# A change to a kernel

A Trainium2 kernel in Tile for eight cores. Each change is traced through the code before it is run; then its result is given, and at the end why.

## The inputs

From the reference program:

~~~python
kernel_name = 'mk_decoder_postln_d1_seqx_r8_1d619e'
~~~

The reference program's inputs, by name, type and shape, before any split over the cores:

~~~text
x: bfloat16 [4, 256, 128]
ctx_1024: bfloat16 [4, 256, 128]
L0_attn_w_qkv: bfloat16 [128, 384]
L0_attn_b_qkv: bfloat16 [384]
L0_attn_w_out: bfloat16 [128, 128]
L0_attn_b_out: bfloat16 [128]
L0_xattn_Wq: bfloat16 [128, 128]
L0_xattn_bq: bfloat16 [128]
L0_xattn_Wk: bfloat16 [128, 128]
L0_xattn_bk: bfloat16 [128]
L0_xattn_Wv: bfloat16 [128, 128]
L0_xattn_bv: bfloat16 [128]
L0_xattn_Wo: bfloat16 [128, 128]
L0_xattn_bo: bfloat16 [128]
L0_ffn_router_w: bfloat16 [16, 128]
L0_ffn_gate_up_w: bfloat16 [16, 128, 256]
L0_ffn_down_w: bfloat16 [16, 128, 128]
L0_ffn_shared_gate_w: bfloat16 [256, 128]
L0_ffn_shared_up_w: bfloat16 [256, 128]
L0_ffn_shared_down_w: bfloat16 [128, 256]
~~~

## The kernel

This version passes the check below.

~~~python
import ml_dtypes
import numpy as np
import concourse.bass as bass
from concourse import mybir
AF = mybir.ActivationFunctionType
ALU = mybir.AluOpType
AX = mybir.AxisListType
dt = mybir.dt
F32, F16, BF16 = dt.float32, dt.float16, dt.bfloat16
SHIFT = 6.5
NEG = -30000.0
R8 = 8 ** -0.5
DEN_LO, DEN_HI = 2e-3, 6e4
PMAX = 0x7B80
SMAX = (SHIFT + float(np.log(61440.0))) / R8
def input_shard_spec():
    return {
        "x": (("core_a", "core_b"), None, None),
        "ctx_1024": (("core_a", "core_b"), None, None),
    }
def _tables():
    p = np.arange(128)
    eye = np.eye(128)
    perm = np.zeros((128, 128))
    perm[p ^ 4, p] = 1.0
    k, q = np.arange(64)[:, None], np.arange(64)[None, :]
    nb = np.zeros((128, 2, 64))
    nb[:64, 0] = np.where(k <= q, 0.0, NEG)
    nb[:64, 1] = np.where(q <= k, 0.0, NEG)
    ii = np.zeros((128, 128))
    ii[:64] = np.concatenate([np.eye(64), np.eye(64)], 1)
    hm = (p[:, None] // 8 % 4 == np.arange(4)[None, :]).astype(np.float32)
    inv = 1.0 / 10000.0 ** (2.0 * (p % 4).astype(np.float32) / 8.0)
    ang = inv[:, None] * np.arange(256, dtype=np.float32)[None, :]
    cos, sin = np.cos(ang), np.sin(ang) * np.where(p % 8 < 4, -1.0, 1.0)[:, None]
    f = lambda *a: np.concatenate(a, 1).astype(np.float16)
    b = lambda *a: np.concatenate(a, 1).astype(ml_dtypes.bfloat16).view(np.float16)
    ch = np.concatenate([hm.view(np.float16), f(hm)], 1)
    return ch, np.concatenate([f(eye, nb.reshape(128, 128), ii), b(perm)], 1), f(cos, sin)
def kernel(tc, ins, outs):
    nc = tc.nc
    out = outs[0][:, :, :]
    ins = {k: v[tuple(slice(None) for _ in v.shape)] for k, v in ins.items()}
    with tc.sbuf_pool(name="sb", bufs=1) as sb, tc.psum_pool(name="ps", bufs=1) as ps:
        every = sb.tile([128, 1024], BF16, name="every")
        with tc.manual_schedule():
            body = _Body(tc, nc, ins, sb, ps, every)
            mine = body.run()
        with tc.If(body.flag < 4096):
            body.safe()
        with tc.collective(replica_groups=[list(range(8))], shared_outs=[every[:]], sems=1) as cc:
            (recv,) = cc.sems
            cc.remote_dma_broadcast_einops(every[:], mine[:], remote_sem=recv, repeat="R (a b) f -> S (R a) (b f)", sizes={"b": 8})
            cc.wait_inc(recv, 16, acquire=[every[:]])
        nc.sync.dma_start(out=out.rearrange("b s f -> (b s f)").rearrange("(p k) -> p k", p=128), in_=every[:])
class _Body:
    def __init__(self, tc, nc, ins, sb, ps, every):
        self.tc, self.nc, self.ins, self.sb, self.ps, self.every = tc, nc, ins, sb, ps, every
        self.sfx = ""
    def T(self, shape, dtype, name):
        return self.sb.tile(shape, dtype, name=name + self.sfx)
    def M(self, shape=(128, 512), dtype=F32):
        return self.ps.tile(list(shape), dtype, name="m", tag="m", bufs=2)
    def D(self, shape=(128, 2, 512), dtype=F32):
        return self.ps.tile(list(shape), dtype, name="D", tag="D", bufs=3)
    def warm(self, ap, n):
        for _ in range(n):
            w = ap.shape[-1]
            rhs = self.wz[:].unsqueeze(1).broadcast_to([128, w // 128, 128])
            self.nc.tensor.matmul(ap.rearrange("p (a b) -> p a b", b=128), lhsT=self.wz[:], rhs=rhs, start=True, stop=True)
    def clamp(self, p):
        p = p.bitcast(dt.int16)
        self.nc.vector.tensor_scalar(out=p, in0=p, scalar1=PMAX, scalar2=None, op0=ALU.min)
    def attn_out(self, po, rc, pt, between=lambda: None):
        DVE, PE = self.nc.vector, self.nc.tensor
        DVE.reciprocal(out=rc, in_=po[:, :, 8])
        on = self.T([128, 16, 8], F16, "on")
        DVE.tensor_tensor(out=on[:], in0=po[:, :, 0:8], in1=rc.unsqueeze(2).broadcast_to([128, 16, 8]), op=ALU.mult)
        between()
        PE.transpose(pt[:], on[:].rearrange("p h d -> p (h d)"), self.id16)
        oT = self.T([128, 128], F16, "oT")
        DVE.tensor_copy(out=oT[:], in_=pt[:])
        return oT
    def rstd(self, py):
        ACT, PE = self.nc.scalar, self.nc.tensor
        sq = self.T([128, 128], F16, "sq")
        ACT.activation(sq[:], py[:, 0], AF.Square, scale=128 ** -0.5)
        PE.matmul(py[:, 1], lhsT=self.onesm[:], rhs=sq[:], start=True, stop=True)
        lr = self.T([128, 2, 128], F32, "lr")
        ACT.activation(lr[:, 0], py[:, 1], AF.Ln, bias=1e-5)
        ACT.activation(lr[:, 1], lr[:, 0], AF.Exp, scale=-0.5)
        return lr[:, 1]
    def run(self):
        nc, ins, T, M, D = self.nc, self.ins, self.T, self.M, self.D
        PE, ACT, DVE, POOL, SP = nc.tensor, nc.scalar, nc.vector, nc.gpsimd, nc.sync
        chnp, c1np, c2np = _tables()
        chd = nc.inline_tensor(chnp, name="tab_ch")
        c1d = nc.inline_tensor(c1np, name="tab_c1")
        c2d = nc.inline_tensor(c2np, name="tab_c2")
        xo = T([128, 2, 128], BF16, "xo")
        ch = T([128, 12], F16, "ch")
        c1 = T([128, 512], F16, "c1")
        wqkv = T([128, 384], BF16, "wqkv")
        bqkv = T([128, 384], BF16, "bqkv")
        ctx = T([128, 2, 128], BF16, "ctx")
        wx = T([128, 4, 128], BF16, "wx")
        c2 = self.c2 = T([128, 2, 256], F16, "c2")
        wout = T([128, 128], BF16, "wout")
        bx = T([128, 5, 128], BF16, "bx")
        rw = T([16, 128], BF16, "rw")
        sgu = T([128, 2, 2, 128], BF16, "sgu")
        sd = T([128, 2, 128], BF16, "sd")
        gu = self.gu = T([128, 16, 256], BF16, "gu")
        dw = self.dw = T([128, 16, 128], BF16, "dw")
        def row(k):
            return ins[k].rearrange("(o e) -> o e", o=1)
        own = self.own = T([128, 128], F16, "own")
        DVE.memset(own[:], 0.0)
        DVE.memset(bqkv[:], 0.0)
        SP.dma_start(out=xo[:], in_=ins["x"][0].rearrange("(p t) d -> p t d", t=2))
        ACT.dma_start(out=wqkv[:], in_=ins["L0_attn_w_qkv"])
        SP.dma_start(out=bqkv[0:1, :], in_=row("L0_attn_b_qkv"))
        SP.dma_start(out=ch[:], in_=chd[:])
        SP.dma_start(out=ctx[:], in_=ins["ctx_1024"][0].rearrange("(t p) d -> p t d", p=128))
        SP.dma_start(out=c1[:], in_=c1d[:])
        SP.dma_start(out=wx[:, 0, :], in_=ins["L0_xattn_Wk"])
        SP.dma_start(out=c2[:].rearrange("p a b -> p (a b)"), in_=c2d[:])
        SP.dma_start(out=wout[:], in_=ins["L0_attn_w_out"])
        SP.dma_start(out=wx[:, 2, :], in_=ins["L0_xattn_Wq"])
        SP.dma_start(out=wx[:, 1, :], in_=ins["L0_xattn_Wv"])
        SP.dma_start(out=wx[:, 3, :], in_=ins["L0_xattn_Wo"])
        SP.dma_start(out=sgu[:, 0], in_=ins["L0_ffn_shared_gate_w"].rearrange("(t p) d -> p t d", p=128))
        SP.dma_start(out=sgu[:, 1], in_=ins["L0_ffn_shared_up_w"].rearrange("(t p) d -> p t d", p=128))
        SP.dma_start(out=sd[:], in_=ins["L0_ffn_shared_down_w"].rearrange("c (t s) -> c t s", t=2))
        SP.dma_start(out=rw[:], in_=ins["L0_ffn_router_w"])
        for a, b in ((0, 6), (6, 11), (11, 16)):
            SP.dma_start(out=gu[:, a:b], in_=ins["L0_ffn_gate_up_w"][a:b].rearrange("e d h -> d e h"))
        for g in range(4):
            SP.dma_start(out=dw[:, 4 * g:4 * g + 4], in_=ins["L0_ffn_down_w"][4 * g:4 * g + 4].rearrange("e h c -> h e c"))
        hmf = ch[:, 0:8].bitcast(F32)
        hm = ch[:, 8:12]
        id16 = self.id16 = c1[:, 0:128]
        ii = self.ii = c1[0:64, 256:384]
        pm = c1[:, 384:512].bitcast(BF16)
        ACT.preload_act_table_set("natural_log_exp_and_others")
        wz = self.wz = T([128, 128], BF16, "wz")
        DVE.memset(wz[:], 0.0)
        ones = self.ones = T([128, 256], BF16, "ones")
        DVE.memset(ones[:], 1.0)
        DVE.memset(bx[:], 0.0)
        bp = T([128, 2, 16, 2, 4], BF16, "bp")
        DVE.memset(bp[:], 0.0)
        half = self.half = DVE.snap(DVE.partition_id() % 2)
        v9 = self.v9 = T([128, 16, 9], F16, "v9")
        vn = self.vn = T([128, 4, 2, 2, 9], F16, "vn")
        pN = self.pN = T([128, 4, 2, 128], F16, "pN")
        cv9 = self.cv9 = T([128, 2, 16, 9], F16, "cv9")
        DVE.memset(v9[:], 1.0)
        DVE.memset(vn[:], 0.0)
        for c in range(2):
            DVE.memset(vn[64 * c:64 * c + 64, :, :, c, 8], 1.0)
        onesm = self.onesm = T([128, 128], F16, "onesm")
        DVE.memset(onesm[:], 1.0)
        floor = self.floor = T([128, 16, 9], BF16, "floor")
        DVE.memset(floor[:], 0.0)
        DVE.memset(floor[:, :, 8], 1e-30)
        ib = self.ib = T([128, 128], BF16, "ib")
        POOL.memset(ib[:], 1.0)
        POOL.affine_select(out=own[0:64], in_=own[0:64], compare_op=ALU.is_ge, fill=NEG, base=64, pattern=[[-1, 128]], channel_multiplier=1)
        POOL.affine_select(out=own[64:128], in_=own[64:128], compare_op=ALU.is_ge, fill=NEG, base=0, pattern=[[1, 128]], channel_multiplier=-1)
        POOL.affine_select(out=ib[:], in_=ib[:], compare_op=ALU.is_equal, fill=0.0, base=0, pattern=[[-1, 128]], channel_multiplier=1)
        rows = ["L0_xattn_bk", "L0_attn_b_out", "L0_xattn_bq", "L0_xattn_bv", "L0_xattn_bo"]
        for n in (0, 2, 1, 4):
            POOL.dma_start(out=bx[0:1, n, :], in_=row(rows[n]))
        POOL.memset(pN[:], 0.0)
        poff = POOL.snap(POOL.partition_id() % 2 * 64)
        nbm = self.nbm = T([64, 64], F16, "nbm")
        POOL.tensor_copy(out=nbm[:], in_=c1[0:64, bass.ds(poff + 128, 64)])
        for n, b in enumerate((0, 2)):
            b4 = bx[0:1, b, :].rearrange("p (h a d) -> p h a d", h=16, a=2)
            POOL.tensor_copy(out=bp[0:1, n, :, 0, :], in_=b4[:, :, 1, :])
            POOL.tensor_copy(out=bp[0:1, n, :, 1, :], in_=b4[:, :, 0, :])
        POOL.dma_start(out=bx[0:1, 3, :], in_=row(rows[3]))
        POOL.memset(cv9[:], 1.0)
        bkp = bp[:, 0].rearrange("p h a d -> p (h a d)")
        bqp = bp[:, 1].rearrange("p h a d -> p (h a d)")
        rec = self.rec = T([128, 32], F32, "rec")
        aoff = self.aoff = ACT.snap(64 - ACT.partition_id() % 2 * 64)
        pkk = D((128, 512))
        sO = [D(), D()]
        def own_mask(j, n):
            PE.matmul(sO[j // 2][:, j % 2, 256 * n:256 * n + 256].rearrange("p (i q) -> p i q", i=2), lhsT=ib[:],
                      rhs=own[:].unsqueeze(1).broadcast_to([128, 2, 128]), start=(n == 0), stop=False)
        self.warm(pkk[:, 0:512], 1)
        self.warm(pkk[:, 0:256], 1)
        for m in range(4):
            own_mask(m // 2, m % 2)
        pxt = M((128, 256), BF16)
        for t in range(2):
            PE.transpose(pxt[:, 128 * t:128 * t + 128], xo[:, t, :], ib[:])
        for m in range(4, 6):
            own_mask(m // 2, m % 2)
        pq = M((128, 128))
        PE.matmul(pq[:], lhsT=bqkv[:, 0:128], rhs=ones[:, 0:128], start=True, stop=False)
        xT = self.xT = T([128, 256], BF16, "xT")
        tok = pxt[:].rearrange("p (t q) -> p q t", t=2)
        DVE.tensor_copy(out=xT[:, 0:128].rearrange("p (q t) -> p q t", t=2), in_=tok[:, bass.ds(half * 64, 64)])
        DVE.tensor_copy(out=xT[:, 128:256].rearrange("p (a q t) -> p a q t", a=2, t=2),
                        in_=tok[:, bass.ds(64 - half * 32, 32)].unsqueeze(1).broadcast_to([128, 2, 32, 2]))
        PE.matmul(pq[:], lhsT=wqkv[:, 0:128], rhs=xT[:, 0:128], start=False, stop=True)
        PE.matmul(pkk[:, 0:192], lhsT=bqkv[:, 128:256], rhs=ones[:, 0:192], start=True, stop=False)
        PE.matmul(pkk[:, 0:128], lhsT=wqkv[:, 128:256], rhs=xT[:, 0:128], start=False, stop=False)
        PE.matmul(pkk[:, 128:192], lhsT=wqkv[:, 128:256], rhs=xT[:, 128:192], start=False, stop=True)
        for m in range(6, 8):
            own_mask(m // 2, m % 2)
        qbd = self.qbd = T([128, 4, 128], F16, "qbd")
        kT = self.kT = T([128, 192], F16, "kT")
        qbn = self.qbn = T([128, 4, 64], F16, "qbn")
        for n in range(2):
            DVE.tensor_tensor(out=qbd[:, 2 * n:2 * n + 2], in0=pq[:].unsqueeze(1).broadcast_to([128, 2, 128]),
                              in1=hm[:, 2 * n:2 * n + 2].unsqueeze(2).broadcast_to([128, 2, 128]), op=ALU.mult)
        DVE.tensor_copy(out=qbn[:], in_=qbd[:, :, bass.ds(64 - half * 64, 64)])
        ACT.activation(kT[:], pkk[:, 0:192], AF.Copy)
        pv2 = M((128, 512))
        pv = pv2[:, 0:256].rearrange("p (a b) -> p a b", a=2)
        for n in range(2):
            for j in range(4):
                r = slice(32 * j, 32 * j + 32)
                PE.matmul(sO[j // 2][:, j % 2, 256 * n:256 * n + 256].rearrange("p (i q) -> p i q", i=2), lhsT=kT[r, 0:128],
                          rhs=qbd[r, 2 * n:2 * n + 2], start=False, stop=(n == 1))
        pO = T([128, 4, 4, 128], F16, "pO")
        sN = [D(), None]
        def nb_scores(t):
            for u in range(2):
                PE.matmul(sN[t][:, u, 0:128].rearrange("p (i q) -> p i q", i=2), lhsT=ii,
                          rhs=nbm[:].unsqueeze(1).broadcast_to([64, 2, 64]), start=True, stop=False)
            for c in range(2):
                for u in range(2):
                    j = 2 * t + u
                    r = slice(32 * j, 32 * j + 32)
                    PE.matmul(sN[t][64 * c:64 * c + 64, u, 0:128].rearrange("p (i q) -> p i q", i=2), lhsT=kT[r, 128:192],
                              rhs=qbn[r, 2 * c:2 * c + 2, :], start=False, stop=True)
        for t in range(2):
            ACT.activation(pO[:, 2 * t:2 * t + 2].rearrange("p j i q -> p j (i q)"), sO[t][:], AF.Exp, scale=R8, bias=-SHIFT)
        pcw = M((128, 4, 128), BF16)
        for t in range(2):
            PE.transpose(pcw[:, t, :], ctx[:, t, :], ib[:])
        for n in range(2):
            PE.transpose(pcw[:, 2 + n, :], wx[:, 0, :], (ib[:], pm)[n])
        for n in range(2):
            PE.matmul(pv[:, n, :], lhsT=xT[:, 128 * n:128 * n + 128], rhs=wqkv[:, 256:384], start=(n == 0), stop=False)
        for n in range(2):
            PE.matmul(pv[:, n, :], lhsT=ones[:, 0:128], rhs=bqkv[:, 256:384], start=False, stop=False)
        pcol = pv2[:, 256:260]
        for n, r in enumerate((bx[:, 1, :], bx[:, 4, :], bx[:, 2, :], bqp)):
            PE.matmul(pcol[:, n:n + 1], lhsT=r, rhs=ones[:, 0:1], start=False, stop=(n == 3))
        nb_scores(0)
        cm = self.cm = T([128, 128], F16, "cm")
        DVE.tensor_scalar(out=cm[:], in0=id16, scalar1=1.0 / 128, scalar2=None, op0=ALU.subtract)
        cw = self.cw = T([128, 8, 128], BF16, "cw")
        DVE.tensor_copy(out=cw[:, 0:4], in_=pcw[:])
        DVE.tensor_copy(out=v9[:, :, 0:8], in_=pv[:, 0].rearrange("p (h d) -> p h d", d=8))
        for c in range(2):
            DVE.tensor_copy(out=vn[64 * c:64 * c + 64, :, :, c, 0:8],
                            in_=pv[64 * c:64 * c + 64, 1].rearrange("p (j c i d) -> p j c i d", j=4, c=2, i=2)[:, :, c])
        bcol = self.bcol = T([128, 4], F32, "bcol")
        DVE.tensor_copy(out=bcol[:], in_=pcol)
        self.clamp(pO[:, 0:2])
        sN[1] = D()
        nb_scores(1)
        cT = cw[:, 0:2].rearrange("p a b -> p (a b)")
        pk = M((128, 2, 256))
        PE.matmul(pk[:, 0, :], lhsT=bx[:, 0, :], rhs=ones[:], start=True, stop=False)
        PE.matmul(pk[:, 1, :], lhsT=bkp, rhs=ones[:], start=False, stop=False)
        PE.matmul(pk[:, 0, :], lhsT=cw[:, 2, :], rhs=cT, start=False, stop=False)
        PE.matmul(pk[:, 1, :], lhsT=cw[:, 3, :], rhs=cT, start=False, stop=True)
        kcs = T([128, 2, 256], F16, "kcs")
        self.clamp(pO[:, 2:4])
        kbd = self.kbd = T([128, 4, 256], F16, "kbd")
        bcl = self.bcl = T([128, 2], BF16, "bcl")
        POOL.tensor_copy(out=bcl[:], in_=bcol[:, 0:2])
        qb0 = T([128, 128], F16, "qb0")
        qb = self.qb = T([128, 128], F16, "qb")
        POOL.tensor_scalar(out=qb0[:], in0=c2[:, 0, bass.ds(poff * 2, 128)], scalar1=bcol[:, 2:3], scalar2=None, op0=ALU.mult)
        POOL.tensor_scalar(out=qb[:], in0=c2[:, 1, bass.ds(poff * 2, 128)], scalar1=bcol[:, 3:4], scalar2=None, op0=ALU.mult)
        pcw2 = D((128, 4, 128), BF16)
        for n in range(2):
            PE.transpose(pcw2[:, 1 + n, :], wx[:, 2, :], (ib[:], pm)[n])
        PE.transpose(pcw2[:, 0, :], wx[:, 1, :], ib[:])
        PE.transpose(pcw2[:, 3, :], wout[:], ib[:])
        po = M((128, 16, 9))
        self.pv_own(po, pO, 0)
        near = pN[:].rearrange("p j i q -> p (j i) q")
        for t in range(2):
            ACT.activation(pN[:, 2 * t:2 * t + 2, :, bass.ds(aoff, 64)], sN[t][:, :, 0:128].rearrange("p u (i q) -> p u i q", i=2), AF.Exp, scale=R8, bias=-SHIFT)
        self.pv_own(po, pO, 1)
        for t in range(2):
            self.clamp(near[:, 4 * t:4 * t + 4, bass.ds(64 - half * 64, 64)])
        DVE.tensor_tensor(out=kcs[:, 0], in0=pk[:, 0], in1=c2[:, 0], op=ALU.mult)
        kr = T([128, 256], F16, "kr")
        POOL.tensor_tensor(out=qb[:], in0=qb0[:], in1=qb[:], op=ALU.add)
        self.pv_nb(po)
        ACT.activation(cw[:, 4:8], pcw2[:], AF.Copy)
        s2 = {(0, 0): D(), (0, 1): D()}
        def x_pre(c, ts, hs=range(4)):
            for i in hs:
                for j in [2 * t + u for t in ts for u in range(2)]:
                    r = slice(32 * j, 32 * j + 32)
                    PE.matmul(s2[c, j // 2][:, j % 2, 128 * i:128 * i + 128], lhsT=kbd[r, i, 128 * c:128 * c + 128], rhs=qb[r, :],
                              start=(i == 0), stop=False)
        def x_scores(c, ts):
            for i in range(4):
                for j in [2 * t + u for t in ts for u in range(2)]:
                    r = slice(32 * j, 32 * j + 32)
                    PE.matmul(s2[c, j // 2][:, j % 2, 128 * i:128 * i + 128], lhsT=kbd[r, i, 128 * c:128 * c + 128], rhs=q1[r, :],
                              start=False, stop=(i == 3))
        abT = T([128, 5, 128], F16, "abT")
        woc = self.woc = abT[:, 2]
        pab = s2[0, 1]
        PE.matmul(pab[:, 0, 0:256].rearrange("p (a b) -> p a b", a=2), lhsT=cm[:], rhs=cw[:, 5:7], start=True, stop=True)
        PE.matmul(pab[:, 0, 256:384], lhsT=cw[:, 7], rhs=cm[:], start=True, stop=True)
        ACT.activation(abT[:, 0:3], pab[:, 0, 0:384].rearrange("p (a b) -> p a b", a=3), AF.Copy)
        wd = s2[0, 0][:, 0, :]
        pq2 = D((128, 2, 128))
        pya = M((128, 2, 128))
        pt = M((128, 128), F16)
        oT = self.attn_out(po, rec[:, 0:16], pt, between=lambda: DVE.tensor_tensor(
            out=kcs[:, 1], in0=pk[:, 1], in1=c2[:, 1], op=ALU.mult))
        DVE.tensor_tensor(out=kr[:], in0=kcs[:, 0, :], in1=kcs[:, 1, :], op=ALU.add)
        PE.matmul(pab[:, 1, 0:256].rearrange("p (a b) -> p a b", a=2), lhsT=cw[:, 7], rhs=abT[:, 0:2], start=True, stop=True)
        ACT.activation(abT[:, 3:5], pab[:, 1, 0:256].rearrange("p (a b) -> p a b", a=2), AF.Copy)
        for n, rhs in enumerate((xT[:, 0:128], bcl[:, 0:1].broadcast_to([128, 128]))):
            PE.matmul(pya[:, 0], lhsT=cm[:], rhs=rhs, start=(n == 0), stop=False)
        PE.matmul(pya[:, 0], lhsT=woc, rhs=oT[:], start=False, stop=True)
        for n, rhs in enumerate((xT[:, 0:128], bcl[:, 0:1].broadcast_to([128, 128]))):
            for a in range(2):
                PE.matmul(pq2[:, a, :], lhsT=abT[:, a], rhs=rhs, start=(n == 0 and a == 0), stop=False)
        for a in range(2):
            PE.matmul(pq2[:, a, :], lhsT=abT[:, 3 + a], rhs=oT[:], start=False, stop=(a == 1))
        qcs = T([128, 2, 128], F16, "qcs")
        for i in range(4):
            if i == 3:
                DVE.tensor_tensor(out=qcs[:], in0=pq2[:], in1=c2[:, :, bass.ds(half * 128, 128)], op=ALU.mult)
            DVE.tensor_scalar(out=kbd[:, i, :], in0=kr[:], scalar1=hmf[:, i:i + 1], scalar2=None, op0=ALU.mult)
        rs1 = self.rstd(pya)
        x_pre(0, (0, 1), (0,))
        pswA = M((128, 7, 128), BF16)
        for a in range(2):
            for t in range(2):
                PE.transpose(pswA[:, 2 * a + t, :], sgu[:, a, t, :], ib[:])
        for t in range(2):
            PE.transpose(pswA[:, 4 + t, :], sd[:, t, :], ib[:])
        PE.transpose(pswA[:, 6, 0:16], rw[:], ib[0:16, 0:16])
        x_pre(0, (0, 1), (1, 2, 3))
        qr = T([128, 128], F16, "qr")
        DVE.tensor_tensor(out=qr[:], in0=qcs[:, 0], in1=qcs[:, 1], op=ALU.add)
        q1 = self.q1 = T([128, 128], F16, "q1")
        DVE.tensor_tensor(out=q1[:], in0=qr[:], in1=rs1, op=ALU.mult)
        x_scores(0, (0, 1))
        x1h = self.x1h = T([128, 128], F16, "x1h")
        x1f = T([128, 128], F32, "x1f")
        DVE.tensor_tensor(out=x1f[:], in0=pya[:, 0], in1=rs1, op=ALU.mult)
        DVE.tensor_copy(out=x1h[:], in_=x1f[:])
        x1l = self.x1l = T([128, 128], F16, "x1l")
        POOL.tensor_tensor(out=x1l[:], in0=x1f[:], in1=x1h[:], op=ALU.subtract)
        sw = self.sw = T([128, 6, 128], BF16, "sw")
        DVE.tensor_copy(out=sw[:], in_=pswA[:, 0:6, :])
        rwT = self.rwT = T([128, 16], F32, "rwT")
        DVE.tensor_copy(out=rwT[:], in_=pswA[:, 6, 0:16])
        POOL.memset(self.every[0:1, 0:1], 0.0)
        pX = T([128, 2, 4, 4, 128], F16, "pX")
        def x_exp(c, t, n=1, bounded=None):
            for u in range(n):
                js = slice(2 * t + u, 2 * t + u + 3 - n)
                ACT.activation(pX[:, c, js].rearrange("p j i q -> p j (i q)"), s2[c, t][:, u:u + 3 - n], AF.Exp, scale=R8, bias=-SHIFT)
            for u in range(n if bounded is None else bounded):
                self.clamp(pX[:, c, 2 * t + u:2 * t + u + 3 - n])
        x_exp(0, 0)
        s2[1, 0] = D()
        x_pre(1, (0,))
        x_scores(1, (0,))
        pcv = M((128, 2, 128))
        for t in range(2):
            PE.matmul(pcv[:, t, :], lhsT=ones[:, 0:128], rhs=bx[:, 3, :], start=(t == 0), stop=False)
        for t in range(2):
            PE.matmul(pcv[:, t, :], lhsT=cw[:, t, :], rhs=cw[:, 4, :], start=False, stop=(t == 1))
        DVE.tensor_copy(out=cv9[:, :, :, 0:8], in_=pcv[:].rearrange("p t (h d) -> p t h d", d=8))
        x_exp(0, 1, bounded=0)
        self.warm(M()[:], 1)
        s2[1, 1] = D()
        x_pre(1, (1,))
        x_scores(1, (1,))
        DVE.tensor_scalar(out=s2[1, 1][:, 1, :], in0=s2[1, 1][:, 1, :], scalar1=SMAX, scalar2=None, op0=ALU.min)
        self.clamp(pX[:, 0, 2:4])
        po2 = M((128, 16, 9))
        self.pv_x(po2, pX, 0, 0)
        py2 = D((128, 2, 4, 128))
        wd = py2[:, 1].rearrange("p a b -> p (a b)")
        py2 = py2[:, 0]
        self.warm(wd, 3)
        pwo = M((128, 128))
        PE.matmul(pwo[:], lhsT=wx[:, 3, :], rhs=cm[:], start=True, stop=True)
        self.pv_x(po2, pX, 0, 1)
        x_exp(1, 0)
        wocT = self.wocT = T([128, 128], F16, "wocT")
        DVE.tensor_copy(out=wocT[:], in_=pwo[:])
        self.y2_pre(py2)
        x_exp(1, 1, 2, 1)
        wd = D()[:, 0, :]
        self.pv_x(po2, pX, 1, 0)
        self.pv_x(po2, pX, 1, 1, 0)
        self.pv_x(po2, pX, 1, 1, 1)
        pt = M((128, 128), F16)
        self.warm(wd, 3)
        oT2 = self.attn_out(po2, rec[:, 16:32], pt)
        self.warm(wd, 1)
        self.warm(wd[:, 0:256], 1)
        PE.matmul(py2[:, 0], lhsT=wocT[:], rhs=oT2[:], start=False, stop=True)
        self.warm(wd, 1)
        rs2 = self.rstd(py2)
        self.warm(wd, 3)
        ACT.preload_act_table_set("silu_and_others")
        self.flag_sum()
        return self.ffn(py2, rs2)
    def pv_own(self, po, pO, t):
        if t == 0:
            self.nc.tensor.matmul(po[:], lhsT=self.onesm[:], rhs=self.floor[:], start=True, stop=False)
        for h in range(8 * t, 8 * t + 8):
            self.nc.tensor.matmul(po[:, h, :], lhsT=pO[:, h // 4, h % 4, :], rhs=self.v9[:, h, :], start=False, stop=False)
    def pv_nb(self, po):
        for j in range(4):
            for i in range(2):
                self.nc.tensor.matmul(po[:, 4 * j + i:4 * j + i + 3:2, :], lhsT=self.pN[:, j, i, :], rhs=self.vn[:, j, i],
                                      start=False, stop=(j == 3 and i == 1))
    def pv_x(self, po, pX, c, t, half=None):
        if c == 0 and t == 0:
            self.nc.tensor.matmul(po[:], lhsT=self.onesm[:], rhs=self.floor[:], start=True, stop=False)
        hs = range(8 * t, 8 * t + 8) if half is None else range(8 * t + 4 * half, 8 * t + 4 * half + 4)
        for h in hs:
            self.nc.tensor.matmul(po[:, h, :], lhsT=pX[:, c, h // 4, h % 4, :], rhs=self.cv9[:, c, h, :], start=False, stop=(c == 1 and h == 15))
    def y2_pre(self, py2):
        PE = self.nc.tensor
        PE.matmul(py2[:, 0], lhsT=self.cm[:], rhs=self.x1h[:], start=True, stop=False)
        PE.matmul(py2[:, 0], lhsT=self.cm[:], rhs=self.x1l[:], start=False, stop=False)
        PE.matmul(py2[:, 0], lhsT=self.cm[:], rhs=self.bcl[:, 1:2].broadcast_to([128, 128]), start=False, stop=False)
    def neg_max_rows(self, mx, nm):
        nc, T, M = self.nc, self.T, self.M
        mb = T([128, 48], BF16, "mb" + nm)
        nc.vector.memset(mb[:], 0.0)
        nc.vector.tensor_scalar(out=mb[:, 0:16], in0=mx, scalar1=-1.0, scalar2=None, op0=ALU.mult)
        nc.vector.scalar_tensor_tensor(out=mb[:, 32:48], in0=mx, scalar=-1.0, in1=mb[:, 0:16], op0=ALU.mult, op1=ALU.subtract)
        pm = M((48, 128), BF16)
        nc.tensor.transpose(pm[:], mb[:], self.ib[:])
        row = T([128, 128], BF16, "mrow" + nm)
        nc.vector.memset(row[:], 0.0)
        nc.vector.tensor_copy(out=row[0:48, :], in_=pm[:])
        return row
    def safe(self):
        nc, T, M, D = self.nc, self.T, self.M, self.D
        PE, ACT, DVE, POOL = nc.tensor, nc.scalar, nc.vector, nc.gpsimd
        self.sfx = "_s"
        ib, kT, qbd, qbn, kbd, cm, cw = self.ib, self.kT, self.qbd, self.qbn, self.kbd, self.cm, self.cw
        rows = [slice(32 * j, 32 * j + 32) for j in range(4)]
        mo = T([128, 16], F32, "mo")
        mn = T([128, 16], F32, "mn")
        near = bass.ds(64 - self.half * 64, 64)
        nbf = T([64, 128], F16, "nbf")
        DVE.memset(nbf[:], NEG)
        DVE.tensor_copy(out=nbf[:, near], in_=self.nbm[:])
        pick = T([128, 16], BF16, "pick")
        DVE.tensor_tensor(out=pick[:], in0=ib[:, 0:16], in1=ib[:, 32:48], op=ALU.add)
        for j, r in enumerate(rows):
            s = M((128, 4, 128))
            PE.matmul(s[:], lhsT=self.own[:], rhs=ib[:].unsqueeze(1).broadcast_to([128, 4, 128]), start=True, stop=False)
            for i in range(4):
                PE.matmul(s[:, i, :], lhsT=qbd[r, i, :], rhs=kT[r, 0:128], start=False, stop=(i == 3))
            DVE.tensor_reduce(out=mo[:, 4 * j:4 * j + 4], in_=s[:], axis=AX.X, op=ALU.max)
            s = M((128, 4, 64))
            PE.matmul(s[:], lhsT=nbf[:], rhs=self.ii[:, 0:64].unsqueeze(1).broadcast_to([64, 4, 64]), start=True, stop=False)
            for i in range(4):
                PE.matmul(s[:, i, :], lhsT=qbd[r, i, :], rhs=kT[r, 128:192], start=False, stop=(i == 3))
            DVE.tensor_reduce(out=mn[:, 4 * j:4 * j + 4], in_=s[:], axis=AX.X, op=ALU.max)
        DVE.tensor_tensor(out=mo[:], in0=mo[:], in1=mn[:], op=ALU.max)
        ro = self.neg_max_rows(mo[:], "o")
        rn = T([128, 64], BF16, "rn")
        DVE.tensor_copy(out=rn[:], in_=ro[:, near])
        pickn = T([128, 4, 2, 2, 64], BF16, "pickn")
        for j in range(4):
            for i in range(2):
                DVE.tensor_copy(out=pickn[:, j, i], in_=pick[:, 4 * j + i:4 * j + i + 3:2].unsqueeze(2).broadcast_to([128, 2, 64]))
        pO = T([128, 4, 4, 128], F16, "pO")
        po = M((128, 16, 9))
        for t in range(2):
            s = D()
            for u in range(2):
                j = 2 * t + u
                PE.matmul(s[:, u, :].rearrange("p (i q) -> p i q", i=4), lhsT=ib[:],
                          rhs=self.own[:].unsqueeze(1).broadcast_to([128, 4, 128]), start=True, stop=False)
                for i in range(4):
                    h = 4 * j + i
                    PE.matmul(s[:, u, 128 * i:128 * i + 128], lhsT=pick[:, h:h + 1].broadcast_to([128, 128]), rhs=ro[:], start=False, stop=False)
                PE.matmul(s[:, u, :].rearrange("p (i q) -> p i q", i=4), lhsT=kT[rows[j], 0:128], rhs=qbd[rows[j]], start=False, stop=True)
            ACT.activation(pO[:, 2 * t:2 * t + 2].rearrange("p j i q -> p j (i q)"), s[:], AF.Exp, scale=R8)
            s = D()
            for u in range(2):
                j = 2 * t + u
                PE.matmul(s[:, u, 0:128].rearrange("p (i q) -> p i q", i=2), lhsT=self.ii,
                          rhs=self.nbm[:].unsqueeze(1).broadcast_to([64, 2, 64]), start=True, stop=False)
                for i in range(2):
                    PE.matmul(s[:, u, 64 * i:64 * i + 64], lhsT=pickn[:, j, i].rearrange("p a b -> p (a b)"), rhs=rn[:],
                              start=False, stop=False)
                for c in range(2):
                    PE.matmul(s[64 * c:64 * c + 64, u, 0:128].rearrange("p (i q) -> p i q", i=2), lhsT=kT[rows[j], 128:192],
                              rhs=qbn[rows[j], 2 * c:2 * c + 2, :], start=False, stop=True)
            ACT.activation(self.pN[:, 2 * t:2 * t + 2, :, bass.ds(self.aoff, 64)],
                           s[:, :, 0:128].rearrange("p u (i q) -> p u i q", i=2), AF.Exp, scale=R8)
        self.pv_own(po, pO, 0)
        self.pv_own(po, pO, 1)
        self.pv_nb(po)
        rec = T([128, 32], F32, "rec")
        pt = M((128, 128), F16)
        oT = self.attn_out(po, rec[:, 0:16], pt)
        py = D((128, 4, 128))
        PE.matmul(py[:, 0], lhsT=cm[:], rhs=self.xT[:, 0:128], start=True, stop=False)
        PE.matmul(py[:, 0], lhsT=cm[:], rhs=self.bcl[:, 0:1].broadcast_to([128, 128]), start=False, stop=False)
        PE.matmul(py[:, 0], lhsT=self.woc, rhs=oT[:], start=False, stop=True)
        rs1 = self.rstd(py)
        x1f = T([128, 128], F32, "x1f")
        x1h = T([128, 128], F16, "x1h")
        x1l = T([128, 128], F16, "x1l")
        DVE.tensor_tensor(out=x1f[:], in0=py[:, 0], in1=rs1, op=ALU.mult)
        DVE.tensor_copy(out=x1h[:], in_=x1f[:])
        DVE.tensor_tensor(out=x1l[:], in0=x1f[:], in1=x1h[:], op=ALU.subtract)
        self.x1h, self.x1l = x1h, x1l
        pq2 = M((128, 2, 128))
        for n in range(2):
            PE.matmul(pq2[:, n, :], lhsT=cw[:, 5 + n, :], rhs=x1h[:], start=(n == 0), stop=(n == 1))
        qcs = T([128, 2, 128], F16, "qcs")
        q1 = T([128, 128], F16, "q1")
        DVE.tensor_tensor(out=qcs[:], in0=pq2[:], in1=self.c2[:, :, bass.ds(self.half * 128, 128)], op=ALU.mult)
        DVE.tensor_tensor(out=q1[:], in0=qcs[:, 0], in1=qcs[:, 1], op=ALU.add)
        mx = T([128, 16], F32, "mx")
        for j, r in enumerate(rows):
            for g in range(2):
                s = M((128, 2, 256))
                for i in range(2):
                    PE.matmul(s[:, i, :], lhsT=self.qb[r, :], rhs=kbd[r, 2 * g + i, :], start=(i == 0), stop=False)
                for i in range(2):
                    PE.matmul(s[:, i, :], lhsT=q1[r, :], rhs=kbd[r, 2 * g + i, :], start=False, stop=(i == 1))
                DVE.tensor_reduce(out=mx[:, 4 * j + 2 * g:4 * j + 2 * g + 2], in_=s[:], axis=AX.X, op=ALU.max)
        rx = self.neg_max_rows(mx[:], "x")
        pX = T([128, 2, 4, 4, 128], F16, "pX")
        for c in range(2):
            for t in range(2):
                s = D()
                for u in range(2):
                    j = 2 * t + u
                    r = rows[j]
                    for i in range(4):
                        h = 4 * j + i
                        PE.matmul(s[:, u, 128 * i:128 * i + 128], lhsT=pick[:, h:h + 1].broadcast_to([128, 128]), rhs=rx[:],
                                  start=(i == 0), stop=False)
                    for i in range(4):
                        for q in (self.qb, q1):
                            PE.matmul(s[:, u, 128 * i:128 * i + 128], lhsT=kbd[r, i, 128 * c:128 * c + 128], rhs=q[r, :],
                                      start=False, stop=(i == 3 and q is q1))
                ACT.activation(pX[:, c, 2 * t:2 * t + 2].rearrange("p j i q -> p j (i q)"), s[:], AF.Exp, scale=R8)
        po2 = M((128, 16, 9))
        for c in range(2):
            for t in range(2):
                self.pv_x(po2, pX, c, t)
        pt = M((128, 128), F16)
        oT2 = self.attn_out(po2, rec[:, 16:32], pt)
        py2 = D((128, 4, 128))
        self.y2_pre(py2)
        PE.matmul(py2[:, 0], lhsT=self.wocT[:], rhs=oT2[:], start=False, stop=True)
        rs2 = self.rstd(py2)
        self.ffn(py2, rs2, safe=True)
    def flag_sum(self):
        POOL, T = self.nc.gpsimd, self.T
        g1, self.g2 = T([128, 32], F16, "g1"), T([128, 32], F16, "g2")
        POOL.tensor_scalar(out=g1[:], in0=self.rec[:], scalar1=1 / DEN_HI, scalar2=None, op0=ALU.is_ge)
        POOL.tensor_scalar(out=self.g2[:], in0=self.rec[:], scalar1=1 / DEN_LO, scalar2=None, op0=ALU.is_le)
        POOL.tensor_tensor(out=self.g2[:], in0=self.g2[:], in1=g1[:], op=ALU.mult)
    def ffn(self, py2, rs2, safe=False):
        nc, T, M, D = self.nc, self.T, self.M, self.D
        PE, ACT, DVE, POOL = nc.tensor, nc.scalar, nc.vector, nc.gpsimd
        gu, dw, sw, id16 = self.gu, self.dw, self.sw, self.id16
        x2h = T([128, 128], F16, "x2h")
        x2f = T([128, 128], F32, "x2f")
        DVE.tensor_tensor(out=x2h[:], in0=py2[:, 0], in1=rs2, op=ALU.mult)
        DVE.tensor_tensor(out=x2f[:], in0=py2[:, 0], in1=rs2, op=ALU.mult)
        G, s_t, hh, us = {}, {}, {}, {}
        nn = lambda g: 4 if g < 4 else 2
        def gate_up(g):
            if g not in G:
                G[g] = D((128, 2, 4, 128)) if g < 4 else M((128, 2, 2, 128))
            n = nn(g)
            for a in range(2):
                for e in range(n):
                    w = gu[:, 4 * g + e, 128 * a:128 * a + 128] if g < 4 else sw[:, 2 * a + e, :]
                    PE.matmul(G[g][:, a, e, :], lhsT=w, rhs=x2h[:],
                              start=(e == 0 and (a == 0 or g < 4)), stop=(e == n - 1 and (a == 1 or g < 4)))
        def silu(g):
            s_t[g] = T([128, 4, 128], BF16, f"s{g}")
            ACT.activation(s_t[g][:, 0:nn(g)], G[g][:, 0, 0:nn(g)], AF.Silu)
        def copy_up(g):
            us[g] = T([128, 4, 128], BF16, f"u{g}")
            ACT.activation(us[g][:], G[g][:, 1], AF.Copy)
        def mul_up(g):
            hh[g] = T([128, 4, 128], BF16, f"hh{g}")
            u = us[g][:] if g in us else G[g][:, 1, 0:nn(g)]
            DVE.tensor_tensor(out=hh[g][:, 0:nn(g)], in0=u, in1=s_t[g][:, 0:nn(g)], op=ALU.mult)
        def mul_w(g, parts=1):
            h2 = T([128, 4, 128], BF16, f"h2{g}")
            for p in range(parts):
                es = slice(4 * p // parts, 4 * (p + 1) // parts)
                DVE.tensor_tensor(out=h2[:, es], in0=pW[g // 2][:, g % 2 * 4 + es.start:g % 2 * 4 + es.stop, :], in1=hh[g][:, es], op=ALU.mult)
            hh[g] = h2
        def down(g):
            for e in range(nn(g)):
                PE.matmul(pyf[:], lhsT=hh[g][:, e, :], rhs=dw[:, 4 * g + e, :] if g < 4 else sw[:, 4 + e, :], start=False, stop=(g == 3 and e == 3))
        pW = {}
        def w_rows(n):
            pW[n] = (M, D)[n]((128, 8, 128), F16)
            for e in range(8):
                PE.transpose(pW[n][:, e, :], wf[:, 8 * n + e:8 * n + e + 1].broadcast_to([128, 128]), id16)
        gate_up(4)
        plg = M((128, 48))
        PE.matmul(plg[:, 0:16], lhsT=x2f[:], rhs=self.rwT[:], start=True, stop=safe)
        if not safe:
            PE.matmul(plg[:, 16:48], lhsT=self.onesm[:], rhs=self.g2[:], start=False, stop=True)
        gate_up(0)
        gate_up(1)
        silu(4)
        m8 = T([128, 8], F32, "m8")
        DVE.max(out=m8[:], in_=plg[:, 0:16])
        DVE.memset(m8[:, 2:8], 3e38)
        if not safe:
            fi = T([1, 1], dt.int32, "fi")
            with nc.allow_low_precision("a count of at most 4096"):
                DVE.tensor_reduce(out=fi[:], in_=plg[0:1, 16:48], axis=AX.X, op=ALU.add)
        lgr = T([128, 16], F32, "lgr")
        DVE.match_replace(out=lgr[:], in_to_replace=m8[:], in_values=plg[:, 0:16], imm_value=-3e38)
        sg = T([128, 16], F32, "sg")
        ACT.activation(sg[:], plg[:, 0:16], AF.Tanh, scale=0.5)
        mk = T([128, 16], F32, "mk")
        DVE.tensor_scalar(out=mk[:], in0=lgr[:], scalar1=-3e38, scalar2=0.5, op0=ALU.is_equal, op1=ALU.mult)
        silu(0)
        silu(1)
        gate_up(2)
        mul_up(4)
        wf = T([128, 16], F16, "wf")
        DVE.scalar_tensor_tensor(out=wf[:], in0=sg[:], scalar=1.0, in1=mk[:], op0=ALU.add, op1=ALU.mult)
        mul_up(0)
        silu(2)
        w_rows(0)
        copy_up(2)
        pyf = M((128, 128))
        gate_up(3)
        PE.matmul(pyf[:], lhsT=x2h[:], rhs=id16, start=True, stop=False)
        down(4)
        mul_up(1)
        w_rows(1)
        mul_w(0)
        mul_up(2)
        silu(3)
        copy_up(3)
        ACT.preload_act_table_set("natural_log_exp_and_others")
        down(0)
        mul_w(1)
        mul_w(2)
        down(1)
        mul_up(3)
        down(2)
        mul_w(3, 2)
        down(3)
        st3 = T([128, 6], F32, "st3")
        mv3 = T([128, 2], F32, "mv3")
        lr3 = T([128, 2], F32, "lr3")
        yc = T([128, 128], F32, "yc")
        DVE.bn_stats(out=st3[:], in_=pyf[:])
        DVE.bn_aggr(out=mv3[:], in_=st3[:])
        ACT.activation(lr3[:, 0:1], mv3[:, 1:2], AF.Ln, bias=1e-5)
        ACT.activation(lr3[:, 1:2], lr3[:, 0:1], AF.Exp, scale=-0.5)
        DVE.tensor_scalar(out=yc[:], in0=pyf[:], scalar1=mv3[:, 0:1], scalar2=None, op0=ALU.subtract)
        if not safe:
            self.flag = nc.values_load(fi[0:1, 0:1], min_val=0, max_val=4096)
            self.mine = T([128, 128], BF16, "mine")
        DVE.tensor_scalar(out=self.mine[:], in0=yc[:], scalar1=lr3[:, 1:2], scalar2=None, op0=ALU.mult)
        return self.mine
~~~

## The check

Each version is built for the chip and then run in the instruction-level simulator with its race detector on. The run must end, and the outputs must be finite and agree with the reference within bounds. A version can fail by a data race, a semaphore race, a deadlock, NaN or inf, wrong values, a read of memory that it has not written, or a refusal by the build. The simulator fills memory that was never written with NaN and refuses most reads of bytes that still belong to an earlier tile. Tile gives a tile its slot at its first write; tiles of one tag take their slots in the order in which the code first writes them, while other ready work may be reordered; a deadlock over slots is found when the kernel is built. The race detector takes semaphore waits and drains, with what follows from them, as order. Queue order serves between TensorE's matmuls and transposes, except in the row-tile case below; on another engine it does not order a compute instruction's write after an earlier compute instruction's read, whatever the distance. It also counts as data races, when nothing orders them, two engines on one PSUM bank and 32-partition quadrant, reads included; two matmuls from different row tiles of one tiling mode into one bank and quadrant; and two Pool instructions in which different Q7 cores both read or both write the same 16 partitions, the cores being counted from each operand's start partition. A wait on an engine's compute instruction covers its earlier compute instructions. Most reads of SBUF or PSUM bytes last written under another tensor's name are refused, padding included.

## Change 1, to the kernel above

~~~diff
--- before.py
+++ after.py
@@ -229,17 +229,17 @@
                 PE.matmul(sO[j // 2][:, j % 2, 256 * n:256 * n + 256].rearrange("p (i q) -> p i q", i=2), lhsT=kT[r, 0:128],
                           rhs=qbd[r, 2 * n:2 * n + 2], start=False, stop=(n == 1))
         pO = T([128, 4, 4, 128], F16, "pO")
-        sN = [D(), None]
-        def nb_scores(t):
-            for u in range(2):
-                PE.matmul(sN[t][:, u, 0:128].rearrange("p (i q) -> p i q", i=2), lhsT=ii,
-                          rhs=nbm[:].unsqueeze(1).broadcast_to([64, 2, 64]), start=True, stop=False)
-            for c in range(2):
-                for u in range(2):
-                    j = 2 * t + u
-                    r = slice(32 * j, 32 * j + 32)
-                    PE.matmul(sN[t][64 * c:64 * c + 64, u, 0:128].rearrange("p (i q) -> p i q", i=2), lhsT=kT[r, 128:192],
-                              rhs=qbn[r, 2 * c:2 * c + 2, :], start=False, stop=True)
+        sN = D()
+        sNv = sN[:, :, 0:256].rearrange("p t (u i q) -> p t u i q", u=2, i=2)
+        def nb_mask():
+            for t in range(2):
+                PE.matmul(sNv[:, t].rearrange("p u i q -> p (u i) q"), lhsT=ii, rhs=nbm[:].unsqueeze(1).broadcast_to([64, 4, 64]),
+                          start=True, stop=False)
+        def nb_scores(n):
+            for j in range(4):
+                r = slice(32 * j, 32 * j + 32)
+                c = (j + n) % 2
+                PE.matmul(sNv[64 * c:64 * c + 64, j // 2, j % 2], lhsT=kT[r, 128:192], rhs=qbn[r, 2 * c:2 * c + 2, :], start=False, stop=(n == 1))
         for t in range(2):
             ACT.activation(pO[:, 2 * t:2 * t + 2].rearrange("p j i q -> p j (i q)"), sO[t][:], AF.Exp, scale=R8, bias=-SHIFT)
         pcw = M((128, 4, 128), BF16)
@@ -251,10 +251,12 @@
             PE.matmul(pv[:, n, :], lhsT=xT[:, 128 * n:128 * n + 128], rhs=wqkv[:, 256:384], start=(n == 0), stop=False)
         for n in range(2):
             PE.matmul(pv[:, n, :], lhsT=ones[:, 0:128], rhs=bqkv[:, 256:384], start=False, stop=False)
+        nb_mask()
+        nb_scores(0)
         pcol = pv2[:, 256:260]
         for n, r in enumerate((bx[:, 1, :], bx[:, 4, :], bx[:, 2, :], bqp)):
             PE.matmul(pcol[:, n:n + 1], lhsT=r, rhs=ones[:, 0:1], start=False, stop=(n == 3))
-        nb_scores(0)
+        nb_scores(1)
         cm = self.cm = T([128, 128], F16, "cm")
         DVE.tensor_scalar(out=cm[:], in0=id16, scalar1=1.0 / 128, scalar2=None, op0=ALU.subtract)
         cw = self.cw = T([128, 8, 128], BF16, "cw")
@@ -266,8 +268,6 @@
         bcol = self.bcol = T([128, 4], F32, "bcol")
         DVE.tensor_copy(out=bcol[:], in_=pcol)
         self.clamp(pO[:, 0:2])
-        sN[1] = D()
-        nb_scores(1)
         cT = cw[:, 0:2].rearrange("p a b -> p (a b)")
         pk = M((128, 2, 256))
         PE.matmul(pk[:, 0, :], lhsT=bx[:, 0, :], rhs=ones[:], start=True, stop=False)
@@ -291,11 +291,10 @@
         po = M((128, 16, 9))
         self.pv_own(po, pO, 0)
         near = pN[:].rearrange("p j i q -> p (j i) q")
-        for t in range(2):
-            ACT.activation(pN[:, 2 * t:2 * t + 2, :, bass.ds(aoff, 64)], sN[t][:, :, 0:128].rearrange("p u (i q) -> p u i q", i=2), AF.Exp, scale=R8, bias=-SHIFT)
+        ACT.activation(near[:, :, bass.ds(aoff, 64)].rearrange("p (t a) q -> p t a q", t=2),
+                       sN[:, :, 0:256].rearrange("p t (a q) -> p t a q", q=64), AF.Exp, scale=R8, bias=-SHIFT)
         self.pv_own(po, pO, 1)
-        for t in range(2):
-            self.clamp(near[:, 4 * t:4 * t + 4, bass.ds(64 - half * 64, 64)])
+        self.clamp(near[:, :, bass.ds(64 - half * 64, 64)])
         DVE.tensor_tensor(out=kcs[:, 0], in0=pk[:, 0], in1=c2[:, 0], op=ALU.mult)
         kr = T([128, 256], F16, "kr")
         POOL.tensor_tensor(out=qb[:], in0=qb0[:], in1=qb[:], op=ALU.add)
@@ -338,9 +337,12 @@
         for a in range(2):
             PE.matmul(pq2[:, a, :], lhsT=abT[:, 3 + a], rhs=oT[:], start=False, stop=(a == 1))
         qcs = T([128, 2, 128], F16, "qcs")
+        qr = T([128, 128], F16, "qr")
         for i in range(4):
-            if i == 3:
+            if i == 1:
                 DVE.tensor_tensor(out=qcs[:], in0=pq2[:], in1=c2[:, :, bass.ds(half * 128, 128)], op=ALU.mult)
+            if i == 2:
+                DVE.tensor_tensor(out=qr[:], in0=qcs[:, 0], in1=qcs[:, 1], op=ALU.add)
             DVE.tensor_scalar(out=kbd[:, i, :], in0=kr[:], scalar1=hmf[:, i:i + 1], scalar2=None, op0=ALU.mult)
         rs1 = self.rstd(pya)
         x_pre(0, (0, 1), (0,))
@@ -352,8 +354,6 @@
             PE.transpose(pswA[:, 4 + t, :], sd[:, t, :], ib[:])
         PE.transpose(pswA[:, 6, 0:16], rw[:], ib[0:16, 0:16])
         x_pre(0, (0, 1), (1, 2, 3))
-        qr = T([128, 128], F16, "qr")
-        DVE.tensor_tensor(out=qr[:], in0=qcs[:, 0], in1=qcs[:, 1], op=ALU.add)
         q1 = self.q1 = T([128, 128], F16, "q1")
         DVE.tensor_tensor(out=q1[:], in0=qr[:], in1=rs1, op=ALU.mult)
         x_scores(0, (0, 1))
~~~

### Trace

1. Hunks in order.
 - Hunk 1: the pair of tag `D` tiles `sN[0]`, `sN[1]` becomes one tile `sN` (two banks, columns 0:256 of each used). `nb_mask` writes each bank once, and `nb_scores(n)` visits all four `j` with `c = (j + n) % 2`.
 - Hunk 2: `nb_mask()` and `nb_scores(0)` go before the four `pcol` matmuls, `nb_scores(1)` after.
 - Hunk 3: the second `D()` and its call go.
 - Hunk 4: the two Exp activations become one, and the two clamps become one.
 - Hunks 5 and 6: `qcs` moves to `i == 1`, `qr` to `i == 2` of the `kbd` loop.

2. Shapes of the mask. `sNv` splits 256 columns as u=2, i=2, q=64. For t=0 the output `"p u i q -> p (u i) q"` is [128,4,64] in bank 0. `lhsT=ii` is [64,128] and the rhs is [64,4,64], so K=64, M=128, N=256. t=1 writes the same in bank 1. Each is the only `start=True` in its bank. By the Trainium skill's page on PSUM, it clears the bank in all four quadrants and then sets the bits of columns 0:256. Every later score matmul adds to the mask, and no second start clears a neighbour.

3. Scores by hand.
 - n=0: j=0 uses rows 0-31, c=0, and writes bank 0, partitions 0-63, columns 0:128. j=1 uses rows 32-63, c=1, and writes bank 0, partitions 64-127, columns 128:256. j=2 has c=0, bank 1, partitions 0-63. j=3 has c=1, bank 1, partitions 64-127.
 - n=1: j=0 has c=1, bank 0, partitions 64-127. j=1 has c=0, bank 0, partitions 0-63. j=2 and j=3 do the same in bank 1.
 - All eight (j, c) pairs occur exactly once. `qbn[r, 2 * c:2 * c + 2, :]` is [32,2,64] against an output of [64,2,64]. Head 4j+2c+i lands at partitions 64c and column block (j, i), as before.

4. Do two row tiles meet in one bank and quadrant? Inside n=0, j=0 and j=1 share bank 0 but sit in quadrants 0-1 and 2-3, which are different quadrants. j=2 and j=3 are alike in bank 1. Inside n=1 the halves are swapped and again disjoint. The old code gave each `j` its own bank, so this sharing is new, but within one call it never reaches one quadrant.

5. Across the calls it does: bank 0, partitions 64-127 is written by row tile 32 (j=1, n=0) and then by row tile 0 (j=0, n=1). Partitions 0-63 see row tile 0, then row tile 32. Between them stand four `PE.matmul(pcol[:, n:n + 1], lhsT=r, rhs=ones[:, 0:1], ...)` with K=128 and M=128. These occupy every row group, in another tiling mode. The first follows j=1 on row group 1, and the last precedes the new j=0 on row group 0. The skill's tensor engine page has matmuls starting and ending in program order and ties overlap to separate row groups, so the full-array matmuls separate the two uses. The kernel is under `tc.manual_schedule()`, so the written order stands. The skill does not spell out how a mode change drains, so some doubt stays here.

6. Mask against scores: the mask covers rows 0-63 with a K=64 tile, while j=2 and j=3 use rows 64-127 in the same bank. The modes differ (64 rows against 32), and the check's clause names row tiles of one tiling mode. The pair lies outside it.

7. Is a missing stop a trouble? j=0's lower half gets `stop=False` only. The skill says `last_mm` has no observable effect on hardware, and j=1 of `nb_scores(1)` writes the same bank and partitions with `stop=True` before the Exp reads them.

8. The `pcol` group: `pv` starts its bank at n=0 with `start=True`, which clears the bits of columns 256:260 too. The pcol columns then overwrite. The interposed matmuls go to `sN` banks, so this bank's bits are untouched.

9. Slots of tag `D` by first write: pkk A, sO0 B, sO1 C, sN A (after the `kT` copy reads pkk), pcw2 B (after the Exp of sO0), pab = `s2[0, 1]` C (after the Exp of sO1), pq2 A (after the single Exp of sN), and `s2[0, 0]` B (after the `cw[:, 4:8]` copy). Next, `s2[1, 0]` can take A, freed by `qcs`. `s2[1, 1]` follows the reads of `s2[0, 0]` or `s2[0, 1]`, both issued before it. Every release belongs to an earlier instruction in program order. The name `wd = s2[0, 0][:, 0, :]` is rebound before any use. No slot cycle appears.

10. Does the earlier PE wait close a cycle? `nb_mask` needs `nbm`, which Pool makes from `c1` (a DMA) after only memsets, selects and DMAs. `qbn` and `kT` come from DVE and ACT work on pq and pkk, already issued. Pool's later `bcl` depends on PE, but it is queued after `nbm`.

11. The Exp: the input `sN[:, :, 0:256]` as "p t (a q)" is [128,2,4,64]. The output `near[:, :, bass.ds(aoff, 64)]` with t=2 is also [128,2,4,64]. Block (t, a) equals (j, i) with j=2t+a//2, i=a%2, matching `pN[:, j, i, :]`. All 512 source columns were written by mask and scores. `near` is bound before this line and views `pN`. ACT may read PSUM and write SBUF F16.

12. The clamp covers `near[:, :, bass.ds(64 - half * 64, 64)]`, [128,8,64]. `aoff` is `64 - partition_id % 2 * 64`, the same value, so it touches exactly the fresh bytes. It waits for ACT through the tile, and `pv_nb` comes after it.

13. `qcs` at i=1 reads pq2, whose last matmuls need `oT` and `abT[:, 3:5]`. `oT` was written by DVE in `attn_out` before this loop. `abT` comes from ACT after `pab[:, 1]`, all issued earlier and needing no later DVE work. At i=2 `qr` reads `qcs` with one `kbd` op between, and the dependence is tracked. `q1` still reads `qr` after both. kbd[:, 0] through kbd[:, 3] are all still written before `x_pre`.

14. PSUM collisions: `sN` is read by ACT only after its last matmul, and pq2's readers are unchanged. The `pcol` and `pv` bank has its DVE reads after all its writes. `safe` uses its own `s` tiles and shared SBUF names with the same contents.

15. Weighing: shapes, mask, slots and moved DVE lines all close. The riskiest access is step 5's, the second row tile into the quadrants of one bank. The full-array `pcol` matmuls between the two calls close it. The forecast is a pass, with a PSUM data race as the remaining way to fail.

Verdict before the run: it passes the check (chance of passing: 80 in 100).

### Result

The version failed with a data race.

~~~text
concourse.bass_interp.WorkerRaceCondition: Worker process crashed during simulation: 1 (exit code 1), 2 (exit code 1), 3 (exit code 1), 4 (exit code 1), 5 (exit code 1), 6 (exit code 1), 7 (exit code 1), 8 (exit code 1)
Worker 1 raised bass_rust.PsumBankConflict: PSUM bank conflict (core 0): PE WRITE(D_236) and the earlier PE WRITE(D_236) both use PSUM bank 0, partitions 64-95, and nothing orders them: the earlier instruction is PE instruction #74 and engine PE is only synchronized with PE instructions through #30. PSUM collision: two Tensor Engine matmuls from different row tiles (stationary operands at SBUF partitions 32 and 0, tiling mode 32x64) write the same PSUM bank quadrant (partitions 64-127 and 64-127) without ordering. The PE array runs different row tiles of one tiling mode concurrently; on trn2 t [cut]
Prior Instruction I-251 :  PE Matmult out=[dt.float32@D_236_set+65664:[[1024, 64], [1, 128]]] in=[dt.float16@qbn_221_set+8320:[[256, 32], [1, 128]], dt.float16@kT_220_set+6272:[[192, 32], [1, 64]]] start_tensor_calc=False stop_tensor_calc=False tile_size=(32, 64) tile_position=(32, 64) ldweights=False  layer=timed_kernel
Current Instruction I-258 :  PE Matmult out=[dt.float32@D_236_set+65536:[[1024, 64], [1, 128]]] in=[dt.float16@qbn_221_set+128:[[256, 32], [1, 128]], dt.float16@kT_220_set+128:[[192, 32], [1, 64]]] start_tensor_calc=False stop_tensor_calc=True tile_size=(32, 64) tile_position=(0, 64) ldweights=False  layer=timed_kernel
Prior Instruction Traceback:
File "kernel.py", line 48, in kernel
mine = body.run()
File "kernel.py", line 255, in run
nb_scores(0)
File "kernel.py", line 242, in nb_scores
PE.matmul(sNv[64 * c:64 * c + 64, j // 2, j % 2], lhsT=kT[r, 128:192], rhs=qbn[r, 2 * c:2 * c + 2, :], start=False, stop=(n == 1))
C
~~~

## Trying a fix

The message pairs two score matmuls in PSUM bank 0, partitions 64-127. I-251 (PE #74) is j=1 of `nb_scores(0)`, stationary rows from partition 32; I-258 is j=0 of `nb_scores(1)`, rows from 0. Both have tiling mode 32x64, and PE is synchronized with itself only through #30. Step 5 names this pair, but the four `pcol` matmuls it relies on are mere queue order, which does not serve across row tiles of one tiling mode in one bank and quadrant. Packing two `j` into one bank set the fault off; j=1 of the second call repeats it on partitions 0-63. The second call needs a wait covering the first. `pv_own(po, pO, 0)` supplies one: it reads `pO[:, 0:2]` after the DVE clamp, queued behind the `bcol` copy, which waits for the `pcol` matmuls. Calling `nb_scores(1)` afterwards keeps the single `sN`.

~~~diff
--- before.py
+++ after.py
@@ -257,5 +257,4 @@
         for n, r in enumerate((bx[:, 1, :], bx[:, 4, :], bx[:, 2, :], bqp)):
             PE.matmul(pcol[:, n:n + 1], lhsT=r, rhs=ones[:, 0:1], start=False, stop=(n == 3))
-        nb_scores(1)
         cm = self.cm = T([128, 128], F16, "cm")
         DVE.tensor_scalar(out=cm[:], in0=id16, scalar1=1.0 / 128, scalar2=None, op0=ALU.subtract)
@@ -291,4 +290,5 @@
         po = M((128, 16, 9))
         self.pv_own(po, pO, 0)
+        nb_scores(1)
         near = pN[:].rearrange("p j i q -> p (j i) q")
         ACT.activation(near[:, :, bass.ds(aoff, 64)].rearrange("p (t a) q -> p t a q", t=2),
~~~

PE waits for the DVE clamp before the second call, and through the `bcol` copy that covers every matmul of `nb_scores(0)`. Both swapped pairs are then ordered. The call still precedes the Exp that reads `sN`, and no tile changes its order of first write. The remaining risk is a fault hidden behind this one, in the merged Exp or the moved `qcs` and `qr`; their shapes and slots appear sound, so a pass is likely. Chance of passing: 88 in 100.

The patched version passed the check.

The run confirms that the PE wait on the DVE clamp, placed before `nb_scores(1)`, satisfies the detector; the patched version was not run on a chip. It cures the fault with a real wait and keeps the single `sN` and the merged Exp. It gives up issuing the second half of the scores early, ahead of `pk` and `pv_own(po, pO, 0)`. "Both swapped pairs" undercounts: bank 1 holds two more, from j=2 and j=3.

## Why change 1 failed

The check states the deciding rule: queue order serves between TensorE's matmuls and transposes, "except in the row-tile case below", two matmuls from different row tiles of one tiling mode, and it goes by bank and quadrant, so disjoint columns do not help. A semaphore chain or a drain has to cover the earlier write. Before the change, `sN[t]` with index `u` gave each `j` its own bank, so no two 32-row tiles met in one quadrant.

For a chip the case is unclear. The Trainium skill's page on PSUM reports measured collisions between different row tiles of one tiling mode in one bank and quadrant. With full-array matmuls in between, it was not run here.

The trace in hindsight. Step 5 went wrong. It found the exact pair, then closed it with "the full-array matmuls separate the two uses". It took in-order start and end, plus occupation of all row groups, for synchronization. `tc.manual_schedule()` fixes the issue order and adds no wait that reaches back to `nb_scores(0)`.

Step 15 ranked the right place as riskiest and closed it with the same argument.

The patched version leaves the packing as it is and moves only the second call behind a PE instruction that already waits on DVE.

To carry over. When packing puts matmuls of different row tiles into one PSUM bank, list the writers of each bank and quadrant. For each pair from different row tiles of one tiling mode, find a semaphore wait or chain of waits, or a drain, that covers the earlier write; intervening full-array matmuls do not count for this detector.
